# A change to a kernel

A Trainium2 kernel in raw Bass. Each change is traced through the code before it is run; then its result is given, and at the end why.

## The inputs

From the reference program:

~~~python
kernel_name = 'mk_decoder_preln_d2_seqx_r8_6a805e'
~~~

The reference program's inputs, by name, type and shape:

~~~text
x: float32 [16, 128, 256]
ctx_2048: float32 [16, 128, 256]
mask_BxSx4224_bf0: bool [16, 128, 528]
L0_attn_wq: float32 [2048, 256]
L0_attn_bq: float32 [2048]
L0_attn_wk: float32 [2048, 256]
L0_attn_bk: float32 [2048]
L0_attn_wv: float32 [2048, 256]
L0_attn_bv: float32 [2048]
L0_attn_wo: float32 [256, 2048]
L0_attn_bo: float32 [256]
L0_attn_ln_g: float32 [256]
L0_attn_ln_b: float32 [256]
L0_xattn_Wh: float32 [2, 128, 128]
L0_xattn_wg_w: float32 [256, 256]
L0_xattn_wo_w: float32 [256, 256]
L0_xattn_gn_gamma: float32 [256]
L0_xattn_gn_beta: float32 [256]
L0_ffn_ln_gamma: float32 [256]
L0_ffn_ln_beta: float32 [256]
L0_ffn_spline_bases: float32 [64, 4, 16]
L0_ffn_spline_slopes: float32 [64, 4, 16]
L0_ffn_output_scale: float32 [64]
L1_attn_w_qkv: float32 [768, 256]
L1_attn_w_out: float32 [256, 256]
L1_xattn_wq: float32 [256, 256]
L1_xattn_wk: float32 [256, 256]
L1_xattn_wv: float32 [256, 256]
L1_xattn_wo: float32 [256, 256]
L1_ffn_sw1: float32 [128, 256]
L1_ffn_swg: float32 [128, 256]
L1_ffn_sw2: float32 [256, 128]
L1_ffn_rw1: float32 [16, 128, 64]
L1_ffn_rwg: float32 [16, 128, 64]
L1_ffn_rw2: float32 [16, 64, 128]
L1_ffn_Wg: float32 [16, 256]
L1_ffn_Wdown: float32 [64, 256]
L1_ffn_Wup: float32 [256, 64]
L1_ffn_biases: float32 [16]
~~~

## The kernel

This version passes the check below. Parts that the changes do not touch are left out, as marked.

~~~python
import numpy as np
import concourse.bass as bass
from concourse import mybir
from concourse.alu_op_type import AluOpType as ALU
from contextlib import ExitStack
F32 = mybir.dt.float32
F32R = mybir.dt.float32r
BF16 = mybir.dt.bfloat16
ACT = mybir.ActivationFunctionType
AX = mybir.AxisListType
B, S, D = 16, 128, 256
KD = D // 128
# ... lines 13 to 17 left out
def wait(eng, sem, value):
    if isinstance(value, int) and value <= 0:
        return
    eng.wait_ge(sem, value)
# ... lines 22 to 26 left out
def finish_stats(nc, dve, done, count, stats, mean, var_eps, tmp, eps):
    half = D // 2
# ... lines 29 to 44 left out
def decoder_kernel(nc, a, out):
    ctx = ExitStack()
    with ctx:
        def sb(name, shape, dt=F32, where=ctx):
            return where.enter_context(nc.sbuf_tensor(name, shape, dt))
        sems_in_use = []
        def sem(name):
            sems_in_use.append(nc.alloc_semaphore(name=name))
            return sems_in_use[-1]
# ... lines 54 to 60 left out
        banks = ctx.enter_context(nc.psum_tensor("banks", [128, 8, 512], F32))
        bank = [banks[:, i, :] for i in range(8)]
        X = sb("X", [128, B, D])
        ident = sb("ident", [128, 128])
# ... lines 65 to 75 left out
    for ins in (lambda: nc.vector.tensor_tensor(square, rstd, rstd, ALU.mult),
                lambda: nc.vector.tensor_tensor(square, square, tmp[:, 4, :], ALU.mult),
                lambda: nc.vector.tensor_scalar(var_eps, square, 1.0 / D, float(eps), ALU.mult, ALU.add)):
# ... lines 79 to 88 left out
def phase_attn0(nc, a, sem, sb_, bank, X, ident, mean, var_eps, rstd, minus_half, stats, ln_tmp):
    local = ExitStack()
    with local:
        def sb(name, shape, dt=F32):
            return sb_(name, shape, dt, local)
        STAGES = 2
        GROUP = 4
        NG = B // GROUP
        GW = GROUP * S
        STEPS = NG * HEADS0
# ... lines 99 to 115 left out
        square = sb("square", [128, B])
# ... lines 117 to 124 left out
        V = sb("V", [128, 2, GROUP, QW])
# ... lines 126 to 197 left out
        with nc.Block() as block:
# ... lines 199 to 417 left out
            def _(pe):
# ... lines 419 to 433 left out
                def project(s, r, g):
                    if r == 0:
                        pe.wait_ge(xT_split, g + 1)
                    if isinstance(g, int) and g == 0 and r % 4 == 0:
                        pe.wait_ge(weights_split, split_by[r // 4, 1])
                    cols = slice(r * DK0, (r + 1) * DK0)
                    for w in range(2):
                        wait(pe, products[w], 2 * s)
                        for k in range(KD):
                            ins = matmul3(nc, QK[w][:], (WH[:, w, k, cols], WL[:, w, k, cols]), (xT_hi[:, k, :], xT_lo[:, k, :]),
                                          first=(k == 0), last=(k == KD - 1))
                        ins.then_inc(projected[w], 1)
                        if w < len(v_at(r)):
                            project_v(s, r, g, *v_at(r)[w])
# ... lines 448 to 472 left out
                def weigh(u, ur):
                    pe.wait_ge(PT_ready, u + 1)
                    if ur % 4 == 0:
                        pe.wait_ge(v_ready, u + GROUP)
                    h = ur % 4
                    for i in range(GROUP):
                        ins = nc.tensor.matmul(PO[:, i * 128:(i + 1) * 128], V[:, ur // 4 % 2, i, h * 128:(h + 1) * 128], PT[:, i, :], start=True, stop=True)
                    ins.then_inc(pv_done, 1)
# ... lines 481 to 510 left out
def phase_retention(nc, a, sem, sb_, bank, X, ident, mean, var_eps, rstd, minus_half, stats, ln_tmp, ahead, ahead_loaded, free_attn0):
    local = ExitStack()
    with local:
        def sb(name, shape, dt=F32):
            return sb_(name, shape, dt, local)
        H_ = 2
        V = sb("ret_V", [128, H_, B, 128])
# ... lines 518 to 534 left out
        TT = sb("ret_TT", [128, 2, H_, 128])
# ... lines 536 to 558 left out
        with nc.Block() as block:
# ... lines 560 to 593 left out
            def _(dve):
# ... lines 595 to 603 left out
                def copy_ctx(b, j):
                    wait(dve, scored, b - 1)
                    at = slice(b * S, (b + 1) * S) if isinstance(b, int) else bass.ds(b * S, S)
# ... lines 607 to 687 left out
        GROUP = 4
# ... lines 689 to 781 left out
def phase_spline(nc, a, sem, sb_, bank, X, ident, mean, var_eps, rstd, minus_half, stats, ln_tmp, w, ahead_loaded, n_ahead):
    local = ExitStack()
    with local:
        def sb(name, shape, dt=F32):
            return sb_(name, shape, dt, local)
# ... lines 787 to 794 left out
        square = sb("sp_square", [128, B])
# ... lines 796 to 848 left out
        rows = lambda ap: ap.rearrange("p (a n) -> p a n", a=1).broadcast_to([128, B // 4, D])
# ... lines 850 to 855 left out
        with nc.Block() as block:
# ... lines 857 to 881 left out
            def _(dve):
# ... lines 883 to 887 left out
                TT, TS, STT = nc.vector.tensor_tensor, nc.vector.tensor_scalar, nc.vector.scalar_tensor_tensor
# ... lines 889 to 1004 left out
            def _(act):
# ... lines 1006 to 1018 left out
                for p in range(B // 2):
                    act.wait_ge(looked_up, p + 1)
                    nc.scalar.activation(flat(found[:, 2 * p:2 * p + 2, :]), bank[5 + p % 3][:, 0:2 * TABW], ACT.Copy).then_inc(found_ready, 1)
def phase_window(nc, a, sem, sb_, bank, X, ident, mean, var_eps, rstd, minus_half, stats, ln_tmp, banks, w, ahead_loaded, n_ahead):
    local = ExitStack()
    with local:
        def sb(name, shape, dt=F32):
            return sb_(name, shape, dt, local)
        NH, DH = 16, 16
# ... lines 1028 to 1045 left out
        V = sb("win_V", [128, 2, 2, NH, 32])
# ... lines 1047 to 1083 left out
        PREP, SC, PTB, OT = bank[0:2], bank[2:6], bank[6], bank[7]
        wide = lambda ap: ap.rearrange("p k b n -> p (k b n)")
        halves = lambda ap: ap.rearrange("p (a n) -> p a n", a=2)
        with nc.Block() as block:
# ... lines 1088 to 1099 left out
            def _(act):
                act.wait_ge(ahead_loaded, n_ahead)
                nc.scalar.activation(qk_hi[:], wqk[:], ACT.Copy).then_inc(w_rounded, 1)
                nc.scalar.activation(w_hi[:], w_in[:], ACT.Copy).then_inc(w_rounded, 1)
                def round_xT(i):
                    act.wait_ge(x_transposed, i + 1)
                    wait(act, v_projected, i)
                    nc.scalar.activation(wide(xT_hi[:]), PREP[i % 2], ACT.Copy).then_inc(xT_hi_ready, 1)
                def round_q(i):
                    act.wait_ge(q_projected, i + 1)
                    wait(act, scored, 4 * (i - 1))
                    nc.scalar.activation(wide(q_hi[:, i % 2]), PREP[(i + 1) % 2], ACT.Copy, scale=scale).then_inc(q_hi_ready, 1)
# ... lines 1112 to 1118 left out
                def take_v(i):
                    act.wait_ge(v_projected, i + 1)
                    wait(act, weighed, 8 * (i - 1))
                    for ql in range(2):
                        src = PREP[(i + 1) % 2].rearrange("p (h l a d) -> p h l a d", l=2, a=2, d=DH)[:, :, ql]
                        dst = V[:, i % 2].rearrange("p b (h l a) d -> p (b h) l a d", l=2, a=2)[:, :, ql, :, DH * ql:DH * ql + DH]
                        ins = nc.scalar.activation(dst, src, ACT.Copy)
                    ins.then_inc(V_ready, 1)
                def exps(h, s):
                    act.wait_ge(max_found, h + 1)
                    wait(act, p_transposed, 2 * (h - 2) + s + 1)
                    for i in range(4):
                        at = 4 * s + i
# ... lines 1132 to 1134 left out
                def round_oT(i):
                    act.wait_ge(weighed, 8 * i + 8)
                    wait(act, out_projected, i)
                    nc.scalar.activation(oT_hi[:].rearrange("p c b n -> p b c n"), OT.rearrange("p (b c n) -> p b c n", b=2, c=2), ACT.Copy).then_inc(oT_hi_ready, 1)
# ... lines 1139 to 1156 left out
            def _(dve):
# ... lines 1158 to 1162 left out
                nc.vector.tensor_copy(ident_b[:], ident[:]).then_inc(consts_made, 1)
                dve.wait_ge(ln, n)
                def normalise(i):
                    dve.wait_ge(rstd_ready, 1 if 2 * i + 1 < FIRST else 2)
                    wait(dve, x_transposed, i)
                    for j in range(2):
                        b = 2 * i + j
                        nc.vector.tensor_scalar(xn[:, j, :], X[:, b, :], mean[:, b:b + 1], rstd[:, b:b + 1], ALU.subtract, ALU.mult).then_inc(xn_ready, 1)
                def split_xT(i):
                    dve.wait_ge(xT_hi_ready, i + 1)
                    nc.vector.tensor_tensor(wide(xT_lo[:]), PREP[i % 2], wide(xT_hi[:]).bitcast(F32), ALU.subtract).then_inc(xT_lo_ready, 1)
                def split_q(i):
                    dve.wait_ge(q_hi_ready, i + 1)
                    nc.vector.scalar_tensor_tensor(wide(q_lo[:, i % 2]), PREP[(i + 1) % 2], scale, wide(q_hi[:, i % 2]).bitcast(F32),
                                                   ALU.mult, ALU.subtract).then_inc(q_lo_ready, 1)
                def split_k(i):
                    dve.wait_ge(k_hi_ready, 2 * i + 2)
                    for par in range(2):
                        nc.vector.scalar_tensor_tensor(k_lo[:, i % 2, :, :, par, :].rearrange("p k b n -> p (k b) n"),
                                                       PREP[i % 2].rearrange("p (k n) -> p k n", n=128), parity[:, par:par + 1],
                                                       k_hi[:, i % 2, :, :, par, :].rearrange("p k b n -> p (k b) n").bitcast(F32),
                                                       ALU.mult, ALU.subtract).then_inc(k_lo_ready, 1)
                def find_max(h):
                    dve.wait_ge(scored, h + 1)
                    at = 2 + 2 * (h % 2)
# ... lines 1188 to 1196 left out
                def split_oT(i):
                    dve.wait_ge(oT_hi_ready, i + 1)
                    nc.vector.tensor_tensor(oT_lo[:].rearrange("p c b n -> p b c n"), OT.rearrange("p (b c n) -> p b c n", b=2, c=2),
                                            oT_hi[:].rearrange("p c b n -> p b c n").bitcast(F32), ALU.subtract).then_inc(oT_lo_ready, 1)
                def add_out(i):
                    dve.wait_ge(out_projected, i + 1)
                    rows = X[:, 2 * i:2 * i + 2, :].rearrange("p b n -> p (b n)")
                    nc.vector.tensor_tensor(rows, PREP[i % 2], rows, ALU.add).then_inc(added, 1)
# ... lines 1205 to 1210 left out
                nc.vector.tensor_tensor(qk_lo[:], wqk[:], qk_hi[:].bitcast(F32), ALU.subtract).then_inc(w_split, 1)
# ... lines 1212 to 1214 left out
                nc.vector.tensor_tensor(w_lo[:], w_in[:], w_hi[:].bitcast(F32), ALU.subtract).then_inc(w_split, 1)
# ... lines 1216 to 1245 left out
            def _(pe):
                def transpose_x(i):
                    pe.wait_ge(xn_ready, 2 * i + 2)
                    wait(pe, V_ready, i)
                    for k in range(KD):
                        for j in range(2):
                            at = (2 * k + j) * 128
                            ins = nc.tensor.transpose(PREP[i % 2][:, at:at + 128], xn[:, j, k * 128:(k + 1) * 128], ident[:])
                    ins.then_inc(x_transposed, 1)
                def project_qk(i, which):
                    dst = PREP[(i + 1 - which) % 2]
# ... lines 1257 to 1288 left out
                def score(h):
# ... lines 1290 to 1296 left out
                    for k in range(KD):
                        for lhs, rhs in ((q_hi, k_lo), (q_lo, k_hi), (q_hi, k_hi)):
                            for s in range(2):
                                rows = slice(32 * (2 * hf + s), 32 * (2 * hf + s) + 32)
# ... lines 1301 to 1309 left out
                def weigh(h, s):
                    i, j, hf = h // 4, h // 2 % 2, h % 2
                    pe.wait_ge(PT_ready, 2 * h + s + 1)
                    if s == 0 and h % 4 == 0:
                        pe.wait_ge(V_ready, i + 1)
                        wait(pe, oT_lo_ready, i)
                    at = (2 * j + hf) * 128
                    for c in range(4):
                        head = 8 * (c // 2) + 2 * (2 * hf + s) + c % 2
                        ins = nc.tensor.matmul(OT[32 * c:32 * c + 32, at:at + 128], V[:, i % 2, j, head, :], PT[:, s, c, :],
                                               start=(s == 0), stop=(s == 1), skip_group_check=True)
                    ins.then_inc(weighed, 1)
# ... lines 1322 to 1345 left out
def phase_cross(nc, a, sem, sb_, bank, X, ident, mean, var_eps, rstd, minus_half, stats, ln_tmp, w):
    local = ExitStack()
    with local:
        def sb(name, shape, dt=F32):
            return sb_(name, shape, dt, local)
# ... lines 1351 to 1360 left out
        V = sb("cr_V", [128, 2, 2, D])
# ... lines 1362 to 1397 left out
        with nc.Block() as block:
            @block.sync
            def _(sp):
                def step(s, j):
                    if live(s):
                        wait(sp, weighed, s - 1)
                        sp.dma_start(kT[:, j, :, 0, :], ctx_columns(a, s)).then_inc(ctx_loaded[j], 16)
                        rows = a["ctx_2048"][s] if isinstance(s, int) else a["ctx_2048"][bass.ds(s, 1)].rearrange("a t d -> (a t) d")
                        sp.dma_start(V[:, j, 0, :], rows).then_inc(ctx_loaded[j], 16)
# ... lines 1407 to 1412 left out
            def _(act):
                nc.scalar.activation(w_hi[:], w_in[:], ACT.Copy).then_inc(w_rounded, 1)
                def step(s, j):
# ... lines 1416 to 1420 left out
                    if live(s):
                        act.wait_ge(x_transposed, s + 1)
                        wait(act, v_projected, s - 1)
                        nc.scalar.activation(flat(xT_full[:, j]), XB[:, 0:D], ACT.Copy).then_inc(xT_full_ready, 1)
                        nc.scalar.activation(flat(xT_hi[:, j]), XB[:, 0:D], ACT.Copy).then_inc(xT_hi_ready, 1)
                    u, i = s - 1, 1 - j
                    if live(u):
                        act.wait_ge(qk_projected, u + 1)
                        wait(act, scored, u)
                        nc.scalar.activation(flat(qT[:]), QKB[:, 0:D], ACT.Copy, scale=1.0 / D ** 0.5).then_inc(qk_ready, 1)
                        nc.scalar.activation(kT[:, i, :, 1, :], QKB[:, D:2 * D].rearrange("p (k n) -> p k n", k=KD), ACT.Copy).then_inc(qk_ready, 1)
                    u = s - 2
                    if live(u):
                        act.wait_ge(p_transposed, u + 1)
                        wait(act, weighed, u)
                        nc.scalar.activation(flat(PT[:]), PB[:, 0:2 * 128], ACT.Copy).then_inc(PT_ready, 1)
                    u, i = s - 1, 1 - j
                    if live(u):
                        act.wait_ge(v_projected, u + 1)
                        wait(act, weighed, u - 1)
                        nc.scalar.activation(V[:, i, 1, :], VB[:, 0:D], ACT.Copy).then_inc(V_ready, 1)
                    u = s - 2
                    if live(u):
                        act.wait_ge(weighed, u + 1)
                        wait(act, out_projected, u)
                        nc.scalar.activation(flat(oT_full[:]), OB[:, 0:D], ACT.Copy).then_inc(oT_full_ready, 1)
                        nc.scalar.activation(flat(oT_hi[:]), OB[:, 0:D], ACT.Copy).then_inc(oT_hi_ready, 1)
                run_pairs(act, step, 2)
            @block.vector
            def _(dve):
                n = finish_stats(nc, dve, ln, 0, stats, mean[:], var_eps[:], ln_tmp, LN_EPS)
                dve.wait_ge(w_rounded, 1)
                nc.vector.tensor_tensor(w_lo[:], w_in[:], w_hi[:].bitcast(F32), ALU.subtract).then_inc(w_split, 1)
                dve.wait_ge(ln, n)
                dve.wait_ge(rstd_ready, 1)
                def normalise(b, j):
                    wait(dve, x_transposed, b - 1)
                    nc.vector.tensor_scalar(xn[:, j, :], batch(X, b), one(mean, b), one(rstd, b), ALU.subtract, ALU.mult).then_inc(xn_ready, 1)
                normalise(0, 0)
                def step(s, j):
# ... lines 1461 to 1468 left out
                    if live(s):
                        dve.wait_ge(xT_hi_ready, s + 1)
                        nc.vector.tensor_tensor(flat(xT_lo[:, j]), flat(xT_full[:, j]), flat(xT_hi[:, j]).bitcast(F32), ALU.subtract).then_inc(xT_lo_ready, 1)
                    u = s - 3
                    if live(u):
                        dve.wait_ge(out_projected, u + 1)
                        nc.vector.tensor_tensor(batch(X, u), OUT[:, 0:D], batch(X, u), ALU.add).then_inc(added, 1)
# ... lines 1476 to 1478 left out
                    if live(u):
                        dve.wait_ge(oT_hi_ready, u + 1)
                        nc.vector.tensor_tensor(flat(oT_lo[:]), flat(oT_full[:]), flat(oT_hi[:]).bitcast(F32), ALU.subtract).then_inc(oT_lo_ready, 1)
# ... lines 1482 to 1548 left out
def phase_moe(nc, a, sem, sb_, bank, X, ident, mean, var_eps, rstd, minus_half, stats, ln_tmp, w, out):
    local = ExitStack()
    with local:
        def sb(name, shape, dt=F32):
            return sb_(name, shape, dt, local)
        E_, LAT, HID, GROUP, EW = 16, 64, 128, 4, 32
        GW = GROUP * S
        NG = B // GROUP
        STEPS = NG * (E_ + 1)
        HALVES = 2 * E_
        SLOTS, GATE_SLOTS = 3, 4
        wg, w_in, sw2, wup, we2 = w["moe_wg"], w["moe_w_in"], w["moe_sw2"], w["moe_wup"], w["moe_we2"]
        route_bias, low_rows = w["moe_route_bias"], w["moe_low_rows"]
        wg_hi = sb("moe_wg_hi", [128, KD, 7 * EW], F32R)
        wg_lo = sb("moe_wg_lo", [128, KD, 7 * EW], F32R)
        w_hi = sb("moe_w_hi", [128, 3, KD, 128], F32R)
        w_lo = sb("moe_w_lo", [128, 3, KD, 128], F32R)
        xn = sb("moe_xn", [128, 2, GROUP, D])
        neg_mean = sb("moe_neg_mean", [128, B])
        XT_hi = sb("moe_XT_hi", [128, KD, NG, GW], F32R)
        XT_lo = sb("moe_XT_lo", [128, KD, NG, GW], F32R)
        lat_hi = sb("moe_lat_hi", [128, GW], F32R)
        XL = sb("moe_XL", [128, NG, GW], F32R)
        logitsT = sb("moe_logitsT", [128, GW])
        gates = sb("moe_gates", [128, B, E_])
        ranked = sb("moe_ranked", [128, B, E_])
        cut = sb("moe_cut", [128, B, E_])
        top = sb("moe_top", [128, B, 8])
        gate_sum = sb("moe_gate_sum", [128, 2, B])
        gates_by_expert = sb("moe_gates_by_expert", [128, E_, NG, GROUP])
        gateT = sb("moe_gateT", [128, 2, 128])
        gate_of = sb("moe_gate_of", [128, GATE_SLOTS, 2, GW])
# ... lines 1581 to 1588 stand in the diff
        acc = sb("moe_acc", [128, 2, GW])
        gate_rows = nc.dram_tensor("moe_gate_rows", (E_, B * S), F32, kind="Internal").ap()
        w_rounded = sem("moe_w_rounded")
        w_split = sem("moe_w_split")
# ... lines 1593 to 1606 left out
        gateT_ready = sem("moe_gateT_ready")
        gates_stored = sem("moe_gates_stored")
        gate_loaded = [sem(f"moe_gate{i}_loaded") for i in range(GATE_SLOTS)]
        lat_projected = sem("moe_lat_projected")
        lat_rounded = sem("moe_lat_rounded")
        XL_ready = sem("moe_XL_ready")
        we_loaded = [sem(f"moe_we{i}") for i in range(SLOTS)]
        we_rounded = sem("moe_we_rounded")
        we_split = sem("moe_we_split")
        gate_ups_done = sem("moe_gate_ups_done")
# ... lines 1617 to 1622 stand in the diff
        acc_added = sem("moe_acc_added")
        shared_out = sem("moe_shared_out")
# ... lines 1625 to 1635 stand in the diff
                def load_expert(e):
                    wait(sp, we_split, e - SLOTS + 1)
                    for i, name in enumerate(("rw1T", "rwgT")):
                        for half in range(2):
                            sp.dma_start(we_in[half * LAT:(half + 1) * LAT, e % SLOTS, i, :], a[name][e]).then_inc(we_loaded[e % SLOTS], 16)
                def load_gate(e):
                    if e >= GATE_SLOTS:
                        sp.wait_ge(weighted_done, 2 * (e - GATE_SLOTS) + 2)
                    row = gate_rows[e].rearrange("(c h n) -> h c n", c=2, h=2)
                    for half in range(2):
                        src = row[half].rearrange("(a c) n -> a c n", a=1).broadcast_to([LAT, 2, GW])
                        sp.dma_start(gate_of[half * LAT:(half + 1) * LAT, e % GATE_SLOTS], src).then_inc(gate_loaded[e % GATE_SLOTS], 16)
                for e in range(SLOTS):
                    load_expert(e)
                sp.wait_ge(gateT_ready, 1)
                sp.dma_start(gate_rows.rearrange("(h e) (b t) -> (e b) h t", h=2, t=S), gateT[:]).then_inc(gates_stored, 16)
# ... lines 1652 to 1654 left out
                for e in range(SLOTS, E_):
                    load_expert(e)
                    if e + 1 >= GATE_SLOTS and e + 1 < E_:
                        load_gate(e + 1)
                for i, p in enumerate(LAST_ORDER):
                    sp.wait_ge(result_ready, i + 1)
                    sp.dma_start(out[2 * p:2 * p + 2].rearrange("b p d -> p b d"), X[:, 2 * p:2 * p + 2, :]).then_inc(stored, 16)
                sp.wait_ge(stored, 16 * (B // 2))
            @block.gpsimd
            def _(pool):
# ... lines 1665 to 1674 stand in the diff
                nc.scalar.activation(wg_hi[:, :, ROUTER], wg[:], ACT.Copy).then_inc(w_rounded, 1)
                nc.scalar.activation(w_hi[:], w_in[:], ACT.Copy).then_inc(w_rounded, 1)
                def normalise(g):
# ... lines 1678 to 1682 left out
                def round_XT(g):
                    act.wait_ge(x_transposed, g + 1)
                    for k in range(KD):
                        nc.scalar.activation(XT_hi[:, k, g, :], XT_BANK[k], ACT.Copy).then_inc(XT_rounded, 1)
                def round_lat(g):
# ... lines 1688 to 1703 stand in the diff
                round_XT(0)
                normalise(2)
                round_XT(1)
# ... lines 1707 to 1713 left out
                nc.scalar.activation(logitsT[:], LOGITS, ACT.Copy).then_inc(logitsT_ready, 1)
                round_lat(3)
                act.wait_ge(logits_transposed, 1)
# ... lines 1717 to 1727 stand in the diff
            @block.vector
            def _(dve):
                count = [0]
# ... lines 1731 to 1734 left out
                TT, TS, STT = nc.vector.tensor_tensor, nc.vector.tensor_scalar, nc.vector.scalar_tensor_tensor
# ... lines 1736 to 1739 left out
                TT(wg_lo[:, :, ROUTER], wg[:], wg_hi[:, :, ROUTER].bitcast(F32), ALU.subtract).then_inc(w_split, 1)
                dve.wait_ge(ln, n)
                for i, some in enumerate((slice(0, GROUP), slice(GROUP, B))):
                    dve.wait_ge(rstd_ready, i + 1)
                    STT(neg_mean[:, some], mean[:, some], -1.0, rstd[:, some], ALU.mult, ALU.mult).then_inc(neg_mean_ready, 1)
                    if i == 0:
                        TT(w_lo[:], w_in[:], w_hi[:].bitcast(F32), ALU.subtract).then_inc(w_split, 1)
                def split_XT(g):
                    for k in range(KD):
                        dve.wait_ge(XT_rounded, KD * g + k + 1)
# ... lines 1750 to 1768 stand in the diff
                    dve.wait_ge(downs_done, n + 1)
                    if c == 0:
# ... lines 1771 to 1777 stand in the diff
                split_XT(2)
                mix_latent(1)
                split_XT(3)
                mix_latent(2)
                mix_latent(3)
                dve.wait_ge(exp_ready, 1)
                link(TS(gates[:], gates[:], 1.0, None, ALU.add))
                link(nc.vector.reciprocal(gates[:], gates[:]))
                link(TT(ranked[:], gates[:], route_bias[:].rearrange("p (a n) -> p a n", a=1).broadcast_to([128, B, E_]), ALU.add))
                gate_hidden(0)
                for b in range(B):
                    ins = nc.vector.max(top[:, b, :], ranked[:, b, :])
                link(ins)
                split_expert(0)
                gate_hidden(1)
# ... lines 1793 to 1795 left out
                gate_hidden(2)
                link(TT(cut[:], cut[:], ranked[:], ALU.not_equal))
                link(TT(gates[:], gates[:], cut[:], ALU.mult))
                link(nc.vector.tensor_reduce(gate_sum[:, 0, :], gates[:], AX.X, ALU.add))
                gate_hidden(3)
                link(nc.vector.reciprocal(gate_sum[:, 1, :], gate_sum[:, 0, :]))
# ... lines 1802 to 1816 stand in the diff
                    rows = X[:, 2 * p:2 * p + 2, :].rearrange("p b n -> p (b n)")
                    TT(rows, bank[p], rows, ALU.add).then_inc(result_ready, 1)
            @block.tensor
            def _(pe):
                def transpose_x(g):
                    pe.wait_ge(xn_ready, GROUP * (g + 1))
                    wait(pe, XT_split, KD * g)
                    for k in range(KD):
                        for i in range(GROUP):
                            ins = nc.tensor.transpose(XT_BANK[k][:, i * 128:(i + 1) * 128], xn[:, g % 2, i, k * 128:(k + 1) * 128], ident[:])
# ... lines 1827 to 1834 left out
                def project(dst, i, g):
                    for k in range(KD):
                        ins = matmul3(nc, dst, (w_hi[:, i, k, :], w_lo[:, i, k, :]), (XT_hi[:, k, g, :], XT_lo[:, k, g, :]),
                                      first=(k == 0), last=(k == KD - 1))
                    return ins
                def project_latent(g):
                    wait(pe, XL_ready, g)
                    project(LAT_BANK, 0, g).then_inc(lat_projected, 1)
                def up_shared(s):
                    wait(pe, relu_done, s - 1)
# ... lines 1845 to 1876 stand in the diff
                    for i in range(2):
                        at = (2 * ip + i) * S
                        nc.tensor.matmul(bank[p][:, i * D:(i + 1) * D], shared[:, g, at:at + S], sw2[:], start=(i == 0), stop=False, skip_group_check=True)
                def latent_up(c, ip):
                    pe.wait_ge(acc_added, HALVES - 3 + c)
                    for i in range(2):
                        at = (2 * ip + i) * S
                        for half in range(2):
                            rows = slice(half * LAT, (half + 1) * LAT)
                            p = 2 * (2 * c + half) + ip
# ... lines 1887 to 1895 left out
                pe.wait_ge(logitsT_ready, 1)
                for i in range(GROUP):
                    ins = nc.tensor.transpose(LOGITS[:, i * S:(i + 1) * S], logitsT[:, i * S:(i + 1) * S], ident[:])
# ... lines 1899 to 1918 stand in the diff
                        latent_up(c, ip)
def weights_ahead(a, sb):
    chunks = lambda name: a[name].rearrange("(k p) n -> p k n", p=128)
    w = {name: sb(name, shape) for name, shape in (
        ("sp_gb", [128, 2, D]), ("sp_slopes", [128, D, 16]), ("sp_rank", [128, 89]), ("sp_table", [64, 129]),
# ... lines 1924 to 1930 stand in the diff
        (w["sp_gb"][:, 0, :], row("L0_ffn_ln_gamma")), (w["sp_gb"][:, 1, :], row("L0_ffn_ln_beta")),
        (w["sp_slopes"][:].rearrange("p d g -> p (d g)"), a["L0_ffn_spline_slopes"].rearrange("(a t) j g -> a (t j g)", a=1).broadcast_to([128, D * 16])),
        (w["sp_rank"][:], a["rank"]),
# ... lines 1934 to 1937 left out
        (w["win_band_in"][:], a["band"]), (w["win_parity"][:], a["parity"]),
        (w["cr_wqk"][:, 0], chunks("x_wqT")), (w["cr_wqk"][:, 1], chunks("x_wkT")),
        (w["cr_w_in"][:, 0], chunks("x_wvT")), (w["cr_w_in"][:, 1], chunks("x_woT")),
        (w["moe_wg"][:], chunks("WgT")), (w["moe_w_in"][:, 0, :, 0:64], chunks("WdownT")), (w["moe_w_in"][:, 0, :, 64:], chunks("WdownT")),
        (w["moe_w_in"][:, 1], chunks("sw1T")), (w["moe_w_in"][:, 2], chunks("swgT")), (w["moe_sw2"][:], a["sw2T"]), (w["moe_wup"][0:64], a["WupT"]), (w["moe_wup"][64:128], a["WupT"]),
        (w["moe_we2"][:], a["rw2T"].rearrange("e h l -> h e l")),
        (w["moe_route_bias"][:], a["L1_ffn_biases"].rearrange("(a n) -> a n", a=1).broadcast_to([128, 16])),
        (w["moe_low_rows"][:], a["low_rows"])]
    return w, transfers
def phase_rest(nc, a, sem, sb, banks, bank, X, ident, mean, var_eps, rstd, minus_half, stats, ln_tmp, out, clear_semaphores, free_attn0):
    t = (nc, a, sem, sb, bank, X, ident, mean, var_eps, rstd, minus_half, stats, ln_tmp)
    w, transfers = weights_ahead(a, sb)
    ahead_loaded = sem("ahead_loaded")
    phase_retention(*t, transfers, ahead_loaded, free_attn0)
# ... lines 1952 to 1956 left out
INPUTS = ["x", "L0_attn_bo", "L0_xattn_Wh", "L0_xattn_wg_w", "L0_xattn_wo_w",
          "L0_xattn_gn_gamma", "L0_xattn_gn_beta", "L0_ffn_ln_gamma", "L0_ffn_ln_beta", "L0_ffn_spline_bases",
          "L0_ffn_spline_slopes", "L0_ffn_output_scale", "ctx_2048", "L1_ffn_biases"]
def kernel(**inputs):
# ... lines 1961 to 1963 left out
    arrays = {n: np.ascontiguousarray(inputs[n]) for n in INPUTS}
    for name, src in (("wqT", "L0_attn_wq"), ("wkT", "L0_attn_wk"), ("wvT", "L0_attn_wv"), ("woT", "L0_attn_wo")):
        arrays[name] = np.ascontiguousarray(np.asarray(inputs[src]).T)
    for name, src in (("ln_gT", "L0_attn_ln_g"), ("ln_bT", "L0_attn_ln_b"), ("bvT", "L0_attn_bv"),
                      ("bqT", "L0_attn_bq"), ("bkT", "L0_attn_bk")):
        arrays[name] = np.ascontiguousarray(np.asarray(inputs[src]).reshape(-1, 128).T)
# ... lines 1970 to 1978 left out
        arrays[name] = np.ascontiguousarray(np.asarray(inputs[src]).T)
    for name, src in (("rw1T", "L1_ffn_rw1"), ("rwgT", "L1_ffn_rwg"), ("rw2T", "L1_ffn_rw2")):
        arrays[name] = np.ascontiguousarray(np.asarray(inputs[src]).transpose(0, 2, 1))
# ... lines 1982 to 1988 left out
    arrays.update(cosT_k=cosT, sinT_k=sinT, cosT_q=cosT * scale, sinT_q=sinT * scale)
    arrays["ident"] = np.eye(128, dtype=f32)
    row, col = np.arange(128)[:, None], np.arange(128)[None, :]
    arrays["causal"] = np.where(col <= row, f32(0), f32(MASKED)).astype(f32)
    gamma = (f32(1.0) - f32(2.0) ** (f32(-5.0) - np.arange(2, dtype=f32))).astype(f32)
    expo = np.arange(S, dtype=f32)[None, :] - np.arange(S, dtype=f32)[:, None]
    with np.errstate(over="ignore"):
        dec = np.where(expo[None] <= 0, gamma[:, None, None] ** expo[None], f32(0)).astype(f32)
    dec = dec / np.sqrt(dec.sum(axis=-1, dtype=f32))[:, None, :]
    arrays["decayT"] = np.ascontiguousarray((dec / np.sqrt(f32(128.0))).astype(f32).transpose(2, 0, 1))
# ... lines 1999 to 2005 stand in the diff
    aps = {n: nc.dram_tensor(f"in_{n}", v.shape, mybir.dt.from_np(v.dtype), kind="ExternalInput").ap() for n, v in arrays.items()}
    out = nc.dram_tensor("out", (B, S, D), F32, kind="ExternalOutput").ap()
    decoder_kernel(nc, aps, out)
    result = run_bass_kernel_spmd(nc, [{f"in_{n}": v for n, v in arrays.items()}], core_ids=[0])
    return result.results[0]["out"]
~~~

## The check

Each version is built for the chip and then run in the instruction-level simulator with its race detector on. The run must end, and the outputs must be finite and agree with the reference within bounds. A version can fail by a data race, a semaphore race, a deadlock, NaN or inf, wrong values, a read of memory that it has not written, or a refusal by the build. The simulator fills memory that was never written with NaN and refuses most reads of bytes that still belong to an earlier tile. The race detector takes semaphore waits and drains, with what follows from them, as order. Queue order serves between TensorE's matmuls and transposes, except in the row-tile case below; on another engine it does not order a compute instruction's write after an earlier compute instruction's read, whatever the distance. It also counts as data races, when nothing orders them, two engines on one PSUM bank and 32-partition quadrant, reads included; two matmuls from different row tiles of one tiling mode into one bank and quadrant; and two Pool instructions in which different Q7 cores both read or both write the same 16 partitions, the cores being counted from each operand's start partition. A wait on an engine's compute instruction covers its earlier compute instructions. Most reads of SBUF or PSUM bytes last written under another tensor's name are refused, padding included.

## Change 1, to the kernel above

~~~diff
--- before.py
+++ after.py
@@ -1581,8 +1581,8 @@
         we_in = sb("moe_we_in", [128, SLOTS, 2, HID])
         we_hi = sb("moe_we_hi", [128, 2, 2, HID], F32R)
         we_lo = sb("moe_we_lo", [128, 2, 2, HID], F32R)
-        relu = sb("moe_relu", [128, 2, GW])
-        squared = sb("moe_squared", [128, 2, GW])
+        relu = sb("moe_relu", [128, 4, GW])
+        squared = sb("moe_squared", [128, 4, GW])
         hidden = sb("moe_hidden", [128, 6, GW])
         shared = sb("moe_shared", [128, NG, GW])
         weighted = sb("moe_weighted", [128, 3, GW])
@@ -1617,6 +1617,7 @@
         ups_done = sem("moe_ups_done")
         relu_done = sem("moe_relu_done")
         square_done = sem("moe_square_done")
+        pool_square_done = sem("moe_pool_square_done")
         hidden_done = sem("moe_hidden_done")
         downs_done = sem("moe_downs_done")
         weighted_done = sem("moe_weighted_done")
@@ -1625,11 +1626,13 @@
         upped = sem("moe_upped")
         result_ready = sem("moe_result_ready")
         stored = sem("moe_stored")
-        UG, U1, Y = bank[0:2], bank[2:5], (bank[6], bank[7], bank[5])
+        UG, U1, Y = bank[0:2], bank[2:6], bank[6:8]
         XT_BANK, LOGITS, LAT_BANK = bank[6:8], bank[5], bank[4]
         LAST_ORDER = (0, 2, 1, 3, 4, 6, 5, 7)
         ROUTER = slice(3 * EW, 3 * EW + E_)
         EXPERT = lambda s: (s // NG - 1, s % NG)
+        on_pool = lambda s: s >= NG and s % 4 == 3
+        act_squares = lambda s: s + 1 - max(0, s // 4 - (0 if s % 4 == 3 else 1)) if s >= NG else s + 1
         with nc.Block() as block:
             @block.sync
             def _(sp):
@@ -1665,10 +1668,21 @@
                 pool.wait_ge(ln, 7)
                 for some in (slice(0, GROUP), slice(GROUP, B)):
                     nc.gpsimd.tensor_tensor(rstd[:, some], var_eps[:, some], minus_half[:, some], ALU.pow).then_inc(rstd_ready, 1)
-                for n in range(2, HALVES):
+                def add(n):
                     pool.wait_ge(weighted_done, n + 1)
                     wait(pool, acc_added, n - 3)
                     nc.gpsimd.tensor_tensor(acc[:, n % 2], acc[:, n % 2], weighted[:, n % 3], ALU.add).then_inc(acc_added, 1)
+                def square(s):
+                    pool.wait_ge(relu_done, s + 1)
+                    wait(pool, hidden_done, s - 3)
+                    nc.gpsimd.tensor_tensor(squared[:, s % 4, :], relu[:, s % 4, :], relu[:, s % 4, :], ALU.mult).then_inc(pool_square_done, 1)
+                for n in range(HALVES):
+                    if n % 2 == 1:
+                        square(NG + 2 * n + 1)
+                    if n >= 5:
+                        add(n - 3)
+                for n in range(HALVES - 3, HALVES):
+                    add(n)
             @block.scalar
             def _(act):
                 act.wait_ge(w_split, 2)
@@ -1688,16 +1702,19 @@
                     act.wait_ge(lat_projected, g + 1)
                     wait(act, XL_ready, g)
                     nc.scalar.activation(lat_hi[:], LAT_BANK, ACT.Copy).then_inc(lat_rounded, 1)
-                def square_relu(s):
-                    act.wait_ge(gate_ups_done, s + 1)
-                    wait(act, square_done, s - 1)
-                    nc.scalar.activation(relu[:, s % 2, :], UG[s % 2], ACT.Relu).then_inc(relu_done, 1)
+                def rectify(s):
+                    act.wait_ge(gate_ups_done, s + 1 if s < NG else NG + (s - NG) // 2 + 1)
+                    if s >= NG + 4 and on_pool(s - 4):
+                        act.wait_ge(pool_square_done, s // 4 - 1)
+                    wait(act, square_done, act_squares(s - 4) if s >= 4 else 0)
+                    nc.scalar.activation(relu[:, s % 4, :], UG[s % 2], ACT.Relu).then_inc(relu_done, 1)
+                def square(s):
                     act.wait_ge(relu_done, s + 1)
-                    wait(act, hidden_done, s - 1)
-                    nc.scalar.activation(squared[:, s % 2, :], relu[:, s % 2, :], ACT.Square).then_inc(square_done, 1)
+                    wait(act, hidden_done, s - 3)
+                    nc.scalar.activation(squared[:, s % 4, :], relu[:, s % 4, :], ACT.Square).then_inc(square_done, 1)
                 def round_expert(e):
                     act.wait_ge(we_loaded[e % SLOTS], 64 * (e // SLOTS + 1))
-                    wait(act, ups_done, NG * (e - 1) + NG if e >= 2 else 0)
+                    wait(act, ups_done, NG + 2 * (e - 1) if e >= 2 else 0)
                     nc.scalar.activation(we_hi[:, e % 2], we_in[:, e % SLOTS], ACT.Copy).then_inc(we_rounded, 1)
                 normalise(0)
                 normalise(1)
@@ -1717,11 +1734,15 @@
                 nc.scalar.activation(gates[:].rearrange("p (i g) e -> p i g e", g=NG), LOGITS.rearrange("p (i g e) -> p i g e", g=NG, e=EW)[:, :, :, 0:E_],
                                      ACT.Exp, scale=-1.0).then_inc(exp_ready, 1)
                 round_expert(0)
-                for s in range(STEPS):
-                    if s == NG + 3:
+                for s in range(0, STEPS, 2):
+                    if s == NG + 2:
                         act.wait_ge(gates_transposed, 1)
-                        nc.scalar.activation(gateT[:].rearrange("p h t -> p (h t)"), LOGITS[:, 0:256], ACT.Copy).then_inc(gateT_ready, 1)
-                    square_relu(s)
+                        nc.scalar.activation(gateT[:].rearrange("p h t -> p (h t)"), Y[1][:, 0:256], ACT.Copy).then_inc(gateT_ready, 1)
+                    rectify(s)
+                    rectify(s + 1)
+                    square(s)
+                    if not on_pool(s + 1):
+                        square(s + 1)
                     e, g = EXPERT(s)
                     if g == 0 and 0 <= e and e + 1 < E_:
                         round_expert(e + 1)
@@ -1750,19 +1771,22 @@
                         TT(XT_lo[:, k, g, :], XT_BANK[k], XT_hi[:, k, g, :].bitcast(F32), ALU.subtract).then_inc(XT_split, 1)
                 def mix_latent(g):
                     dve.wait_ge(lat_rounded, g + 1)
-                    STT(XL[:, g, :], lat_hi[:].bitcast(F32), low_rows[:, 0:1], LAT_BANK, ALU.mult, ALU.add).then_inc(XL_ready, 1)
+                    STT(XL[:, g, :], lat_hi[:].bitcast(F32), low_rows[:, g % 2:g % 2 + 1], LAT_BANK, ALU.mult, ALU.add).then_inc(XL_ready, 1)
                 def gate_hidden(s):
-                    dve.wait_ge(ups_done, s + 1)
-                    dve.wait_ge(square_done, s + 1)
+                    dve.wait_ge(ups_done, s + 1 if s < NG else NG + (s - NG) // 2 + 1)
+                    if on_pool(s):
+                        dve.wait_ge(pool_square_done, s // 4)
+                    else:
+                        dve.wait_ge(square_done, act_squares(s))
                     if s < NG:
                         dst = shared[:, s, :]
                     else:
                         wait(dve, downs_done, (s - NG - 6) // 2 + 1)
                         dst = hidden[:, s % 6, :]
-                    TT(dst, U1[s % 3], squared[:, s % 2, :], ALU.mult).then_inc(hidden_done, 1)
+                    TT(dst, U1[s % 4], squared[:, s % 4, :], ALU.mult).then_inc(hidden_done, 1)
                 def split_expert(e):
                     dve.wait_ge(we_rounded, e + 1)
-                    wait(dve, ups_done, NG * (e - 1) + NG if e >= 2 else 0)
+                    wait(dve, ups_done, NG + 2 * (e - 1) if e >= 2 else 0)
                     TT(we_lo[:, e % 2], we_in[:, e % SLOTS], we_hi[:, e % 2].bitcast(F32), ALU.subtract).then_inc(we_split, 1)
                 def weigh(n):
                     e, c = n // 2, n % 2
@@ -1771,7 +1795,7 @@
                         dve.wait_ge(gate_loaded[e % GATE_SLOTS], 32 * (e // GATE_SLOTS + 1))
                     wait(dve, acc_added, n - 4)
                     dst = acc[:, c] if e == 0 else weighted[:, n % 3]
-                    TT(dst, Y[n % 3], gate_of[:, e % GATE_SLOTS, c, :], ALU.mult).then_inc(weighted_done, 1)
+                    TT(dst, Y[n % 2], gate_of[:, e % GATE_SLOTS, c, :], ALU.mult).then_inc(weighted_done, 1)
                 split_XT(0)
                 split_XT(1)
                 mix_latent(0)
@@ -1802,15 +1826,14 @@
                 link(TS(gate_sum[:, 1, :], gate_sum[:, 1, :], 2.5, None, ALU.mult))
                 TT(gates_by_expert[:].rearrange("p e g i -> p i g e"), gates[:].rearrange("p (i g) e -> p i g e", g=NG),
                    gate_sum[:, 1, :].rearrange("p (i g a) -> p i g a", g=NG, a=1).broadcast_to([128, GROUP, NG, E_]), ALU.mult).then_inc(gates_ready, 1)
-                for s in range(4, STEPS):
-                    gate_hidden(s)
-                    e, g = EXPERT(s)
-                    if g == 1 and e + 1 < E_:
-                        split_expert(e + 1)
-                    n = (s - 8) // 2
-                    if s % 2 == 0 and n >= 0:
-                        weigh(n)
-                for n in range((STEPS - 9) // 2 + 1, HALVES):
+                for n in range(HALVES):
+                    gate_hidden(NG + 2 * n)
+                    gate_hidden(NG + 2 * n + 1)
+                    if n % 2 == 0 and n // 2 + 1 < E_:
+                        split_expert(n // 2 + 1)
+                    if n >= 3:
+                        weigh(n - 3)
+                for n in range(HALVES - 3, HALVES):
                     weigh(n)
                 for i, p in enumerate(LAST_ORDER):
                     dve.wait_ge(upped, 4 * (i // 2 + 1))
@@ -1845,32 +1868,37 @@
                     project(UG[s % 2], 2, s).then_inc(gate_ups_done, 1)
                     if s == 2:
                         pe.wait_ge(XL_ready, NG)
-                    wait(pe, hidden_done, s - 2)
-                    project(U1[s % 3], 1, s).then_inc(ups_done, 1)
-                def up_expert(s):
-                    e, g = EXPERT(s)
-                    if g == 0:
+                    project(U1[s], 1, s).then_inc(ups_done, 1)
+                def up_pair(n):
+                    e, c = n // 2, n % 2
+                    s = NG + 2 * n
+                    if c == 0:
                         pe.wait_ge(we_split, e + 1)
-                    for i, dst, done in ((1, UG[s % 2], gate_ups_done), (0, U1[s % 3], ups_done)):
-                        wait(pe, relu_done, s - 1)
-                        if i == 0:
-                            wait(pe, hidden_done, s - 2)
-                        nc.tensor.matmul(dst, we_hi[:, e % 2, i, :], XL[:, g, :], start=True, stop=False)
-                        nc.tensor.matmul(dst, we_lo[:, e % 2, i, :], XL[:, g, :], start=False, stop=True).then_inc(done, 1)
+                    low, high = slice(0, LAT), slice(LAT, 128)
+                    for i, dst, done in ((1, UG, gate_ups_done), (0, U1[s % 4:s % 4 + 2], ups_done)):
+                        if i == 1:
+                            pe.wait_ge(relu_done, s)
+                        else:
+                            pe.wait_ge(hidden_done, s - 2)
+                        for weight, swap, start in ((we_hi, 0, True), (we_lo, 0, False), (we_hi, 1, False)):
+                            for half, rows in enumerate((low, high)):
+                                at = half ^ swap
+                                ins = nc.tensor.matmul(dst[at], weight[rows, e % 2, i, :], XL[rows, 2 * c + at, :], start=start, stop=swap == 1)
+                        ins.then_inc(done, 1)
                 def down(n):
                     e, c = n // 2, n % 2
                     pe.wait_ge(hidden_done, NG + 2 * n + 2)
-                    wait(pe, weighted_done, n - 2)
-                    if n == 2:
+                    wait(pe, weighted_done, n - 1)
+                    if n == 1:
                         pe.wait_ge(gateT_ready, 1)
                     for half in range(2):
-                        ins = nc.tensor.matmul(Y[n % 3][half * LAT:(half + 1) * LAT, :], we2[:, e, :], hidden[:, (NG + 2 * n + half) % 6, :], start=True, stop=True)
+                        ins = nc.tensor.matmul(Y[n % 2][half * LAT:(half + 1) * LAT, :], we2[:, e, :], hidden[:, (NG + 2 * n + half) % 6, :], start=True, stop=True)
                     ins.then_inc(downs_done, 1)
                 def shared_up(p):
                     if p < 2:
                         pe.wait_ge(relu_done, STEPS - 1 + p)
-                    elif p < 5:
-                        pe.wait_ge(hidden_done, (STEPS - 1, STEPS, STEPS - 2)[p - 2])
+                    elif p < 6:
+                        pe.wait_ge(hidden_done, STEPS - 5 + p)
                     else:
                         pe.wait_ge(weighted_done, HALVES - 7 + p)
                     g, ip = p // 2, p % 2
@@ -1899,20 +1927,20 @@
                 ins.then_inc(logits_transposed, 1)
                 for s in range(NG):
                     up_shared(s)
-                for s in range(NG, STEPS):
-                    up_expert(s)
-                    if s == NG + 1:
+                for n in range(HALVES):
+                    up_pair(n)
+                    if n == 1:
                         pe.wait_ge(gates_ready, 1)
                         for h in range(2):
-                            ins = nc.tensor.transpose(LOGITS[:, h * 128:(h + 1) * 128], gates_by_expert[:, 8 * h:8 * h + 8].rearrange("p e g i -> p (e g i)"), ident[:])
+                            ins = nc.tensor.transpose(Y[1][:, h * 128:(h + 1) * 128], gates_by_expert[:, 8 * h:8 * h + 8].rearrange("p e g i -> p (e g i)"), ident[:])
                         ins.then_inc(gates_transposed, 1)
-                    n = (s - NG - 3) // 2
-                    if s % 2 == 1 and n >= 0:
-                        down(n)
-                for p in (4, 0, 1):
+                    if n >= 2:
+                        down(n - 2)
+                down(HALVES - 2)
+                for p in (0, 1, 2, 3):
                     shared_up(p)
                 down(HALVES - 1)
-                for p in (2, 3, 5, 6, 7):
+                for p in (4, 5, 6, 7):
                     shared_up(p)
                 for c in range(2):
                     for ip in range(2):
@@ -1924,7 +1952,7 @@
         ("win_wqk", [128, KD, 2 * D]), ("win_w_in", [128, 2, KD, D]), ("win_band_in", [128, 128]), ("win_parity", [128, 2]),
         ("cr_wqk", [128, 2, KD, D]), ("cr_w_in", [128, 2, KD, D]),
         ("moe_wg", [128, KD, 16]), ("moe_w_in", [128, 3, KD, 128]), ("moe_sw2", [128, D]), ("moe_wup", [128, D]),
-        ("moe_we2", [128, 16, 64]), ("moe_route_bias", [128, 16]), ("moe_low_rows", [128, 1]))}
+        ("moe_we2", [128, 16, 64]), ("moe_route_bias", [128, 16]), ("moe_low_rows", [128, 2]))}
     qkv = chunks("w_qkvT")
     row = lambda name: a[name].rearrange("(a n) -> a n", a=1).broadcast_to([128, D])
     transfers = [
@@ -1999,7 +2027,7 @@
     arrays["band"] = np.where((col <= row) & (col >= row - 64), f32(0), f32(MASKED)).astype(f32)
     head = np.arange(128) // 16
     arrays["parity"] = np.stack([head % 2 == 0, head % 2 == 1], axis=1).astype(f32)
-    arrays["low_rows"] = np.where(np.arange(128)[:, None] < 64, f32(0), f32(-1)).astype(f32)
+    arrays["low_rows"] = np.where((np.arange(128)[:, None] < 64) == (np.arange(2)[None, :] == 0), f32(0), f32(-1)).astype(f32)
     ranks = np.concatenate([np.arange(63, -1, -1), np.arange(7, -1, -1), np.arange(17)]).astype(f32)
     arrays["rank"] = np.tile(ranks, (128, 1))
     nc = bacc.Bacc("TRN2", target_bir_lowering=False, num_devices=1)
~~~

### Trace

1. Hunks in order.
   - `relu` and `squared` go from 2 to 4 slots, 4096 bytes more each per partition.
   - New semaphore `pool_square_done`.
   - `U1` becomes banks 2-5 and `Y` becomes banks 6-7; new lambdas `on_pool` and `act_squares`.
   - Pool gains `square(s)` beside `add(n)`.
   - ACT: `square_relu` splits into `rectify` and `square`, run in pairs; `gateT` is read from `Y[1]`; `round_expert` waits on pair counts.
   - DVE: `mix_latent` takes a `low_rows` column by group parity; `gate_hidden`, `split_expert` and `weigh` get new counts and slots; the main loop runs by pairs.
   - PE: `up_shared` loses its `hidden_done` wait; `up_expert` becomes `up_pair` with 64-row operands; `down`, `shared_up`, the gate transpose and the loop are reindexed.
   - `moe_low_rows` becomes `[128, 2]`, with a matching host array.
   - Constants: NG = 4, STEPS = 68, HALVES = 32, GW = 512, LAT = 64.

2. Space and new operands. Growth is 8 KiB per partition; the total cannot be formed from the printed lines. `[128, 2]` matches the host array, and its transfer copies the whole AP. The Pool `tensor_tensor` has SBUF operands only, so no PSUM is touched from Pool.

3. Do the square counts agree? ACT squares s = 0..6, then 8, 9, 10, 12 and so on. `act_squares(6)` = 7, matching squares 0..6. `act_squares(8)` = 9 - (2 - 1) = 8, right. `act_squares(11)` = 12 - 2 = 10, which is 0-6 and 8-10, right. Pool squares 7, 11, ..., 67; `gate_hidden(7)` asks for `pool_square_done` 7 // 4 = 1, and s = 67 asks for 16, the number of odd n below 32. `rectify(11)` asks for 11 // 4 - 1 = 1, the square of 7 in the same slot. For `squared`, `hidden_done` s - 3 covers s - 4. These counts fit.

4. Bank 5 is both `LOGITS` and `U1[3]`. Could `up_shared(3)` overwrite logits that ACT's Exp still reads? It opens with `wait(pe, relu_done, s - 1)`, so 2. The second `rectify` follows Exp on ACT, and a wait on an engine's compute instruction covers its earlier compute instructions. `U1[2]` = bank 4 = `LAT_BANK` is held by `pe.wait_ge(XL_ready, NG)` at s = 2. Both reuses are ordered.

5. Bank 7 takes the gate transpose at n = 1. The PE waits `gates_ready`, issued by DVE after all the `split_XT` calls, and the `relu_done` waits cover ACT's `round_XT`. `down(1)` is the first write of Y[1] afterwards and has `pe.wait_ge(gateT_ready, 1)` under `n == 1`. ACT's copy waits `gates_transposed`. That chain is closed.

6. Deadlock, first trips. `up_pair(0)` (s = 4) wants `relu_done` 4 and `hidden_done` 2. `up_pair(1)` wants 6 and 4. The transpose then runs, ACT at s = 6 passes `gates_transposed`, and `rectify(6)` and `rectify(7)` follow. `up_pair(2)` wants `relu_done` 8 and `hidden_done` 6, supplied by DVE iteration 0. Then `down(0)` wants `hidden_done` 6.
   Middle, DVE iteration n: `gate_hidden(2n+5)` at odd n needs Pool's `square` at Pool trip n, which follows `add(n-4)`, which needs `weigh(n-4)` from DVE iteration n - 1. `weigh(n-3)` needs `down(n-3)`, issued at PE trip n - 1. `weigh(m)` needs `acc_added` m - 4, which is `add(m-3)`, reached by Pool three trips earlier.
   Tail: `shared_up(0)` wants `relu_done` 67; `shared_up(2..5)` want `hidden_done` 65..68, matching banks 2..5 for s = 64..67; `shared_up(6)` wants `weighted_done` 31, for half 30 in bank 6. No cycle appears.

7. Reuse in `up_pair`. UG banks: `relu_done` s covers both earlier readers. U1: s % 4 alternates banks 2-3 and 4-5, and `hidden_done` s - 2 covers steps s - 4 and s - 3. `ups_done` = NG + 2(e - 1) covers expert e - 2 for the rounded weight slot. These hold.

8. Arithmetic of `up_pair`. `low_rows` column 0 is 0 on rows below 64 and -1 above, so an even group has the full latent low and the remainder high; column 1 is the reverse. With `at = half ^ swap`, half 0 unswapped reads low rows of group 2c (full), half 1 unswapped reads high rows of group 2c + 1 (full), and the swapped trip reads the remainders. The three terms are hi·full, lo·full and hi·remainder. Values and start flags are sound if the writes are ordered.

9. Are they ordered? The removed code used all 128 rows: `we_hi[:, e % 2, i, :], XL[:, g, :]`. The new call is
   `nc.tensor.matmul(dst[at], weight[rows, e % 2, i, :], XL[rows, 2 * c + at, :], ...)`
   with `rows` 0-63 or 64-127. The Trainium skill's page on TensorE says the row position follows from where the operands start in SBUF, so these are two row tiles of one 64-row mode. For n = 0, i = 1 the issue order is:
   - hi: low rows to bank 0, high rows to bank 1;
   - lo: low rows to bank 0, high rows to bank 1;
   - hi swapped: low rows to bank 1, high rows to bank 0.

   The fourth and fifth matmuls are adjacent: high tile into bank 1, then low tile into bank 1. Each writes HID = 128 output partitions, so all four quadrants are shared. The third and sixth do the same on bank 0.

10. Does anything separate the tiles? The only waits stand before the `for weight, swap, start` loop, and the only increment is `ins.then_inc(done, 1)` after it. The skill's PSUM page says different row tiles may not access one bank at the same time and leaves the synchronisation to software; two such TensorE writes raise a collision or give wrong sums. Program order of matmuls does not serve, since the check excepts row tiles from queue order. Alternating `half` keeps each neighbouring pair on different banks except where `swap` flips, and there nothing closes the gap.

11. Other half-row use: `latent_up` takes 64-row slices but picks `p = 2 * (2 * c + half) + ip`, so its two tiles go to different banks. `down` uses full rows and splits output partitions, which are column tiles. Neither shares the fault.

12. Weighing. The counts, slots and bank hand-overs hold, and the sums would be right in order. The fault of steps 9 and 10 is met on every call of `up_pair`, first at n = 0 in banks 0 and 1, independent of the schedule of other engines. The forecast is a PSUM data race between matmuls of different row tiles.

Verdict before the run: it fails with a data race (chance of passing: 6 in 100).

### Result

The version failed with a data race.

~~~text
PsumBankConflict: PSUM bank conflict (core 0): PE WRITE(banks) and the earlier PE WRITE(banks) both use PSUM bank 1, partitions 0-31, and nothing orders them: the earlier instruction is PE instruction #5197 and engine PE is only synchronized with PE instructions through #5187. PSUM collision: two Tensor Engine matmuls from different row tiles (stationary operands at SBUF partitions 64 and 0, tiling mode 64x128) write the same PSUM bank quadrant (partitions 0-127 and 0-127) without ordering. The PE array runs different row tiles of one tiling mode concurrently; on trn2 this is NRT error 1004 (PSUM_COLLISION) at 4 or more fp32 columns per matmul and silently wrong sums at 1-2 columns.
Prior Instruction I-11623 :  PE Matmult out=[dt.float32@banks_set+512:[[4096, 128], [1, 512]]] in=[dt.float32r@moe_XL_set+131584:[[2048, 64], [1, 512]], dt.float32r@moe_we_lo_set+32896:[[512, 64], [1, 128]]] start_tensor_calc=False stop_tensor_calc=False tile_size=(64, 128) tile_position=(64, 0) 
Current Instruction I-11624 :  PE Matmult out=[dt.float32@banks_set+512:[[4096, 128], [1, 512]]] in=[dt.float32r@moe_XL_set+512:[[2048, 64], [1, 512]], dt.float32r@moe_we_hi_set+128:[[512, 64], [1, 128]]] start_tensor_calc=False stop_tensor_calc=True tile_size=(64, 128) tile_position=(0, 0) 
~~~

## Trying a fix

Steps 9 and 10 already found this: in `up_pair(0)` with i = 1, the `we_lo` matmul at partitions 64 (I-11623) and the swapped `we_hi` matmul at 0 (I-11624) both write bank 1. A repair can put a completion wait before the swapped pair, on every call, for `UG` and `U1`.

~~~diff
--- before.py
+++ after.py
@@ -1619,4 +1619,5 @@
         square_done = sem("moe_square_done")
         pool_square_done = sem("moe_pool_square_done")
+        straight_done = sem("moe_straight_done")
         hidden_done = sem("moe_hidden_done")
         downs_done = sem("moe_downs_done")
@@ -1882,7 +1883,11 @@
                             pe.wait_ge(hidden_done, s - 2)
                         for weight, swap, start in ((we_hi, 0, True), (we_lo, 0, False), (we_hi, 1, False)):
+                            if swap == 1:
+                                pe.wait_ge(straight_done, 2 * n + 2 - i)
                             for half, rows in enumerate((low, high)):
                                 at = half ^ swap
                                 ins = nc.tensor.matmul(dst[at], weight[rows, e % 2, i, :], XL[rows, 2 * c + at, :], start=start, stop=swap == 1)
+                            if weight is we_lo:
+                                ins.then_inc(straight_done, 1)
                         ins.then_inc(done, 1)
                 def down(n):
~~~

The fourth matmul's increment covers the four unswapped ones, and i = 1 then i = 0 give counts 2n + 1 and 2n + 2, which the PE itself supplies, so no deadlock is added. Between calls `relu_done` and `hidden_done` already imply that the swapped matmuls completed. Only the PE raises and awaits the semaphore. The remaining risk is one more semaphore, or a fault in the new schedule that the early stop hid; the printed counts show none. Chance of passing: 88 in 100.

The patched version passed the check.

The run confirms that with the wait before the swapped pair the race is gone and the values agree; no second fault showed. The patched version was not run on a chip. The patch cures the fault, since every swapped matmul now starts after the four straight ones complete. It gives up the overlap of the swapped pair with them.

## Why change 1 failed

The deciding rule, from the Trainium skill's PSUM page and the message, is that different row tiles of one tiling mode may not write one bank and quadrant unsynchronised. Before the change `up_expert` used all 128 rows per matmul, so these accumulations had no second row tile and queue order served.

A chip would be harmed too: the matmuls stream 512 fp32 columns, and the page gives error 1004 from 4 columns up.

The trace in hindsight. The forecast was right, and by the right cause. Steps 9 and 10 decided it.

Step 8 is loose on the word "full", in "hi·full" and in "lo·full". `XL` is F32R, so by the code's own rounding pattern the stored term is the rounded latent; in "hi·full" a literal full term plus the remainder would count the remainder twice. With the word read so, the three terms hold, and the patched version's values agree with the reference.

The remaining counts recompute as stated. The patched version leaves the square, bank and Pool counts of steps 3 to 7 unchanged, so its simulator pass supports them.

To carry over. When a full-row matmul is split into row tiles, list the target bank and quadrants of every matmul by row tile, whether it accumulates or not; two row tiles of one tiling mode that write one bank and quadrant with only queue order between them can collide, since queue order does not cover different row tiles.
